# A change to a kernel

A Trainium2 kernel in Tile. Each change is traced through the code before it is run; then its result is given, and at the end why.

## The inputs

From the reference program:

~~~python
kernel_name = 'mk_conv_seq_d2_conv_nchw512_56f4fe'
~~~

The reference program's inputs, by name, type and shape:

~~~text
x: float32 [4, 512, 64, 64]
L0_conv_wq: float32 [512, 512]
L0_conv_wk: float32 [512, 512]
L0_conv_wv: float32 [512, 512]
L0_conv_dw_kernel: float32 [1536, 1, 5, 5]
L0_conv_pw_kernel: float32 [1536, 8, 1, 1]
L0_conv_proj_kernel: float32 [512, 1024, 1, 1]
L0_conv_bn_gamma: float32 [512]
L0_conv_bn_beta: float32 [512]
L0_conv_bn_mean: float32 [512]
L0_conv_bn_var: float32 [512]
L1_conv_w_branch: float32 [4, 128, 512]
L1_conv_b_branch: float32 [4, 128]
L1_conv_bn_gamma: float32 [4, 128]
L1_conv_bn_beta: float32 [4, 128]
L1_conv_w_att1: float32 [64, 512]
L1_conv_b_att1: float32 [64]
L1_conv_w_att2: float32 [512, 64]
L1_conv_b_att2: float32 [512]
L1_conv_w_fuse: float32 [512, 512]
L1_conv_b_fuse: float32 [512]
L1_conv_ln_gamma: float32 [512]
L1_conv_ln_beta: float32 [512]
~~~

## The kernel

This version passes the check below. Parts that the changes do not touch are left out, as marked.

~~~python
from contextlib import ExitStack
import concourse.bass as bass
import concourse.tile as tile
from concourse import mybir
from concourse.bass import ts
from concourse._compat import with_exitstack
F32 = mybir.dt.float32
AF = mybir.ActivationFunctionType
ALU = mybir.AluOpType
AX = mybir.AxisListType
B, C, H, W = 4, 512, 64, 64
N = H * W
P = 128
NCH = C // P
NG = 4
NJ = N // 512
WB = W + 2
KEY, VALUE, QUERY = range(3)
(V_BNG, V_BNB, V_BNM, V_BNV, V_BRB, V_BRG, V_BRBETA, V_ATT2, V_LNG, V_LNB, V_FB) = range(11)
NV = 11
ATT_EPS = 1e-15
BN0_EPS = 1e-5
BN1_SCALE = 1.0 / (1.0 + 1e-5) ** 0.5
SOBEL_EPS = 1e-8
LN_EPS = 1e-6
HB, WH = H // 2, W // 2
STRIPS = [(half, k) for half in range(2) for k in range(4)]
KV_ORDER = (1, 0, 2, 3, 4, 5, 6, 7)
Q_ORDER = (6, 7, 5, 4, 3, 2, 1, 0)
OUT_STRIPS = [(half, u, row) for half in range(2) for u in range(2) for row in range(2)]
BLOCKS = [(dx, dy) for dx in (0, -1, 1) for dy in (0, -1, 1)]
VROW = (W + 4) * 66
PATCH = 4 * 8 * 66
CONST = {}
_at = 0
for _name, _n in (("ident", P), ("bdmask", P), ("hmask", 32), ("spread", P), ("csum", P), ("jmask", 4), ("esel", 8)):
    CONST[_name] = slice(_at, _at + _n)
    _at += _n
NCONST = _at
SHARE_Y, SHARE_E, SHARE_F = 90.0, 450.0, 100.0
WAIT_Y, WAIT_E, WAIT_F = 32.0, 16.0, 26.0
FILL_Y, FILL_F = 6.9, 2.95
FILL_FIRST, FILL_ATT = 34.0, 18.0
ALONE = 10
FILL_EACH = ((NCH * NJ - ALONE) * FILL_Y + 40 * FILL_F - FILL_FIRST - FILL_ATT) / (4 * NJ // 2 - 1)
LEFT_E = 14.0
T_PROJ, T_TURN, T_SCORES, T_CONV, T_CORR, T_SMALL = 3.4, 0.5, 0.3, 9.6, 1.0, 0.9
WORK, VALS = 18, 3
def _span(d, n):
    return max(0, -d), n - max(0, d)
@with_exitstack
def conv_seq_kernel(
    ctx: ExitStack, tc, x, wqkv, dpk, wtab, proj, projc, pwk, bn0, consts, vec, watt1, batt1, watt2, wbr, wfuse, out
):
    nc = tc.nc
    const = ctx.enter_context(tc.tile_pool(name="const", bufs=1))
    small = ctx.enter_context(tc.tile_pool(name="small", bufs=2))
    psum = ctx.enter_context(tc.tile_pool(name="psum", bufs=4, space=bass.MemoryType.PSUM))
    dram = ctx.enter_context(tc.tile_pool(name="dram", bufs=2, space=bass.MemoryType.DRAM))
    front = ctx.enter_context(ExitStack())
    keep = front.enter_context(tc.tile_pool(name="keep", bufs=1))
    xst = front.enter_context(tc.tile_pool(name="xst", bufs=5))
    mini = front.enter_context(tc.tile_pool(name="mini", bufs=2))
    gw = front.enter_context(tc.tile_pool(name="gw", bufs=2))
    vals = front.enter_context(tc.tile_pool(name="vals", bufs=VALS))
    work = front.enter_context(tc.tile_pool(name="work", bufs=WORK))
    ctx.enter_context(tc.manual_schedule(engines={mybir.EngineType.PE}))
    def work_tile(name, n=512):
        return work.tile([P, 512], F32, tag="w", name=name)[:, :n]
    def ps_tile(name):
        return psum.tile([P, 512], F32, tag="ps", name=name)
    def quad_tiles(name):
        return [psum.tile([P, 512], F32, tag="quad", name=name) for _ in range(4)]
    def squares(ap):
        return ap.rearrange("p (b r x c) -> p r c x b", b=8, r=2, c=2)
    def every(ap, c):
        return ap.rearrange("p (n c) -> p c n", c=4)[:, c, :]
    def rows(ap, width=W):
        return ap.rearrange("p (r c) -> p r c", c=width)
    consts_sb = const.tile([P, NCONST], F32, name="consts_sb")
    table = {name: consts_sb[:, at] for name, at in CONST.items()}
    ident, bdmask, hmask, spread = table["ident"], table["bdmask"], table["hmask"], table["spread"]
    vec_sb = const.tile([P, NV, 4], F32, name="vec_sb")
    batt1_sb = const.tile([64, 1], F32, name="batt1_sb")
    def const_col(name, value):
        t = const.tile([P, 1], F32, name=name)
        nc.gpsimd.memset(t, value)
        return t
# ... lines 89 to 92 left out
    ones = const.tile([P, P], F32, name="ones")
    nc.gpsimd.memset(ones, 1.0)
    inps = {}
    for t in (KEY, QUERY):
        inps[t] = keep.tile([P, 4, HB + 2, WH], F32, name=f"inp{t}")
# ... lines 98 to 100 left out
    for n in range(3):
        vt = keep.tile([P, 4, 4, 33], F32, name=f"vt{n}")
        nc.gpsimd.memset(vt, 1.0)
        vts.append(vt)
    near = [dram.tile([2, H + 4, W + 4, 66], F32, name=f"near{n}", bufs=1) for n in range(2)]
    mixed = dram.tile([NG, P, C], F32, name="mixed", bufs=1)
    def near_border(v):
        zeros = vals.tile([P, PATCH], F32, name="zeros", tag="vals")
        nc.gpsimd.memset(zeros, 0.0)
        for at in (0, W + 2):
            for half in (v[0], v[1]):
                nc.sync.dma_start(
                    out=half[:, at : at + 2, :].rearrange("r x d -> r (x d)"), in_=zeros[0 : H + 4, 0:132]
                )
                nc.sync.dma_start(
                    out=half[at : at + 2, :, :].rearrange("r x d -> x r d"),
                    in_=zeros[0 : W + 4, 0:132].rearrange("p (r d) -> p r d", r=2),
                )
    inv0 = const.tile([P, 4], F32, name="inv0")
    shift0 = const.tile([P, 4], F32, name="shift0")
    inv0_row = const.tile([P, C], F32, name="inv0_row")
    scale1 = const.tile([P, 4], F32, name="scale1")
    shift1 = const.tile([P, 4], F32, name="shift1")
    fbias = const.tile([P, 4], F32, name="fbias")
# ... lines 125 to 142 left out
    def center_bias():
        fb_ps = ps_tile("fb_ps")
        nc.tensor.matmul(fb_ps[:, 0:4], lhsT=ones, rhs=vec_sb[:, V_FB, :], start=True, stop=True)
        fb_mean = const.tile([P, 1], F32, name="fb_mean")
        nc.vector.tensor_reduce(fb_mean, fb_ps[:, 0:4], AX.X, ALU.add)
        nc.vector.tensor_scalar(fb_mean, fb_mean, 1.0 / C, None, ALU.mult)
        nc.vector.tensor_scalar(fbias, vec_sb[:, V_FB, :], fb_mean, None, ALU.subtract)
    ys = [dram.tile([4, P, WB, WB], F32, name=f"y{n}", bufs=1) for n in range(2)]
    zero_row = const.tile([P, NCH, WB], F32, name="zero_row")
    nc.gpsimd.memset(zero_row, 0.0)
    def border(y):
        for r in (0, H + 1):
            nc.sync.dma_start(out=y[:, :, r, :].rearrange("c p w -> p c w"), in_=zero_row)
    xs = {}
    first = ExitStack()
    x_first = first.enter_context(tc.tile_pool(name="x_first", bufs=12, side="right"))
    class Group:
        def __init__(self, b, heads, cheads, folded, g):
            self.b, self.heads, self.cheads, self.folded, self.g = b, heads, cheads, folded, g
            self.near_dram = near[(NG * b + g) % 2]
            self.w, self.mat = {}, {}
            self.strip, self.rq, self.held, self.conv, self.near = {}, {}, {}, {}, {}
            self.nears = iter([(half, jp, b) for half in range(2) for jp in range(2) for b in range(2)])
        def load_w(self, t):
            self.w[t] = gw.tile([P, NCH, P], F32, name="w_sb", tag="w_sb", bufs=3)
            nc.sync.dma_start(out=self.w[t], in_=wqkv[self.g, t])
        def load_mat(self, t):
            dp = gw.tile([P, 4, 44], F32, name="dp_sb", tag="dp_sb", bufs=2)
            nc.sync.dma_start(out=dp, in_=dpk[self.g, t // QUERY])
            self.mat[t] = gw.tile([P, 4, 36, 8], F32, name="mat", tag="mat")
            nc.gpsimd.tensor_tensor(
                self.mat[t],
                dp[:, :, 0:36].unsqueeze(3).to_broadcast([P, 4, 36, 8]),
                dp[:, :, 36:44].unsqueeze(2).to_broadcast([P, 4, 36, 8]),
                ALU.mult,
            )
        def load_x(self, j):
            xs[self.b, j] = []
            for n in range(2):
                pool = x_first if self.b == 0 and j not in Q_ORDER[:2] else xst
                xt = pool.tile([P, 2, 512], F32, name="xt", tag="xt")
                nc.sync.dma_start(out=xt, in_=x[self.b, j, :, 2 * n : 2 * n + 2, :])
                xs[self.b, j] += [xt[:, 0, :], xt[:, 1, :]]
# ... lines 186 to 189 left out
            ps = ps_tile("proj")
# ... lines 191 to 196 left out
            s = work_tile("strip")
            nc.scalar.copy(s, ps)
            if t == QUERY:
                self.rq[j] = work_tile("rq")
# ... lines 201 to 207 left out
        def values(self, j):
            half, k = STRIPS[j]
            ps = ps_tile("val")
            for c in range(4):
                for n in range(NCH):
                    nc.tensor.matmul(
                        ps[:, ts(c, P)], lhsT=every(xs[self.b, j][n], c), rhs=self.w[VALUE][:, n, :],
                        start=(n == 0), stop=(n == NCH - 1),
                    )
            if self.b and j not in Q_ORDER[:2]:
                del xs[self.b, j]
            vt = vts[KV_ORDER.index(j) % 3]
            nc.vector.tensor_copy(
                vt.rearrange("p c q d -> p (c q) d")[:, :, 0:32], ps.rearrange("p (a d) -> p a d", d=32)
            )
            row, col = divmod(k, 2)
            for jp in range(2):
                nc.sync.dma_start(
                    out=self.near_dram[
                        jp, 2 + row + 32 * half : 2 + row + 32 * half + 32 : 2, 2 + col : 2 + col + W : 2, :
                    ].rearrange("r (x c) d -> r x c d", c=4),
                    in_=vt[:, :, 2 * jp : 2 * jp + 2, :].rearrange("p c q d -> p c (q d)"),
                )
        def turn(self, j):
            kt_ps = ps_tile("tr")
            for c in range(4):
                nc.tensor.transpose(kt_ps[:, ts(c, P)], every(self.strip[j], c), ident)
            kt = work_tile("kt")
            nc.scalar.activation(kt, kt_ps, AF.Relu)
            self.held[j] = kt, vts[KV_ORDER.index(j) % 3]
            del self.strip[j]
        def scores(self, j):
# ... lines 240 to 247 left out
            if j == KV_ORDER[0]:
                self.s = mini.tile([P, 33], F32, name="s_sb")
# ... lines 250 to 252 left out
            if j == KV_ORDER[-1]:
                self.ks = mini.tile([P, 32], F32, name="ks_sb")
                nc.vector.tensor_scalar(self.ks, hmask, self.s[:, 32:33], None, ALU.mult)
                self.sb = mini.tile([P, 4, 32], F32, name="sbd", bufs=1)
# ... lines 257 to 260 left out
        def fold_turn(self):
            t_ps = ps_tile("st")
            nc.tensor.transpose(t_ps[:, 0:P], self.sb.rearrange("p q d -> p (q d)"), ident)
            self.st = mini.tile([P, P], F32, name="stt", bufs=1)
            nc.scalar.copy(self.st, t_ps[:, 0:P])
            self.p = work_tile("p")
            nc.sync.dma_start(out=self.p, in_=proj[self.g])
        def fold(self):
            ps = ps_tile("fold")
            nc.tensor.matmul(ps, lhsT=self.st, rhs=self.p, start=True, stop=True)
            f = work_tile("f")
            nc.vector.tensor_mul(f, ps, inv0_row)
            nc.sync.dma_start(out=self.folded[0, :, self.g, :], in_=f)
        def invert(self, den):
            rec = work_tile("rec")
            nc.vector.tensor_scalar(rec, den, ATT_EPS, None, ALU.add)
            nc.vector.reciprocal(rec, rec)
            return rec
        def denominators(self, half):
            den = ps_tile("den")
            for k in range(4):
                nc.tensor.matmul(
                    den[32 * k : 32 * k + 32, :], lhsT=self.ks, rhs=self.rq[4 * half + k], start=True, stop=True
                )
            self.rec = self.invert(den)
        def spread_out(self, rec):
            banks = quad_tiles("over")
            for k in range(4):
                q = slice(32 * k, 32 * k + 32)
                nc.tensor.matmul(banks[k], lhsT=spread[q, :], rhs=rec[q, :], start=True, stop=True)
            return banks
        def divide(self, half):
            banks = self.spread_out(self.rec)
            for k in range(4):
                q = work_tile("q")
                nc.vector.tensor_mul(q, self.rq.pop(4 * half + k), banks[k])
                row, col = divmod(k, 2)
                nc.sync.dma_start(
                    out=self.heads[half, :, row, :, self.g, col, :].rearrange("u p x -> p u x"),
                    in_=q.rearrange("p (u x) -> p u x", u=2),
                )
        def convolve(self, t, half):
            banks = quad_tiles("cv")
            for n, (dx, dy) in enumerate(BLOCKS):
                c0, c1 = _span(dx, WH)
                at = 4 * (3 * (dx + 1) + dy + 1)
                r0 = 1 + 16 * half + dy
                for j in range(4):
                    for i in range(4):
                        q = slice(32 * i, 32 * i + 32)
                        nc.tensor.matmul(
                            rows(banks[i], WH)[32 * j : 32 * j + 32, :, c0:c1],
                            lhsT=self.mat[t][q, j, at : at + 4, :],
                            rhs=inps[t][q, j, r0 : r0 + 16, c0 + dx : c1 + dx],
                            start=(n == 0), stop=(n == len(BLOCKS) - 1),
                        )
            outs = []
            for i in range(4):
                o = work_tile("co")
                if t == KEY:
                    if half == 0 and i == 0:
                        self.ksum = mini.tile([P, 4, 4], F32, name="ksum")
                    for r in range(2):
                        nc.scalar.activation(
                            o.rearrange("p (r c x b) -> p r c x b", r=2, c=2, b=8)[:, r], squares(banks[i])[:, r],
                            AF.Relu, accum_out=self.ksum[:, 2 * half + r, i : i + 1],
                        )
                else:
                    nc.scalar.activation(o, banks[i], AF.Relu)
                outs.append(o)
            self.conv[t] = outs
        def conv_turn(self, half, i):
            kt_ps = ps_tile("ctr")
            for c in range(4):
                nc.tensor.transpose(kt_ps[:, ts(c, P)], self.conv[KEY][i][:, ts(c, P)], ident)
            kt = work_tile("ckt")
            nc.scalar.copy(kt, kt_ps)
            self.held["c", i] = kt
        def load_near(self, count):
            for _ in range(count):
                half, jp, b = at = next(self.nears, (None,) * 3)
                if half is not None:
                    self.near[at] = vals.tile([P, PATCH], F32, name="near", tag="vals")
                    for part in range(2):
                        v = self.near_dram[jp, 4 * (8 * half + b), 32 * part]
                        nc.sync.dma_start(
                            out=self.near[at][64 * part : 64 * part + 64, :],
                            in_=bass.AP(v.tensor, v.offset, [[4 * 66, 8], [VROW, 32], [1, 8 * 66]]),
                        )
        def correlate(self, half, jp, step):
            if step == 0:
                self.banks = [psum.tile([P, 512], F32, tag="quad", name="corr") for _ in range(2)]
            b, r = step // 2, step % 2
            v = self.near[half, jp, b].rearrange("p (r x d) -> p r x d", r=4, x=8)
            r0, r1 = (2 * r, 4) if b == 0 else (0, 2 + 2 * r)
            w0 = 4 * b + r0 - 2 * r
            for n in (2 * r, 2 * r + 1):
                c0 = 2 * (n % 2)
                for jj in range(2):
                    for i in range(4):
                        at = P * n + 32 * (2 * jp + jj)
                        nc.tensor.matmul(
                            self.banks[jj][32 * i : 32 * i + 32, 48 * w0 : 48 * (w0 + r1 - r0)],
                            lhsT=self.held["c", i][:, at : at + 32],
                            rhs=v[:, r0:r1, c0 : c0 + 6, 33 * jj + 8 * i : 33 * jj + 8 * i + 8],
                            start=(b == 0 and n == 0), stop=(b == 1 and n == 3),
                        )
            if step == 3:
                self.weigh(half, jp)
            if step % 2:
                del self.near[half, jp, b]
                self.load_near(1)
        def weigh(self, half, jp):
            if half == 0 and jp == 0:
                self.ct = mini.tile([P, 2, 4, 8], F32, name="ct", bufs=1)
            for n in range(2):
                w = work_tile("weighed", 288)
                nc.vector.tensor_mul(w, self.banks[n][:, 0:288], self.wtab[:, 2 * jp + n, :])
                nc.vector.tensor_reduce(
                    self.ct[:, half, 2 * jp + n, :], w.rearrange("p (a d) -> p d a", d=8), AX.X, ALU.add
                )
        def load_wtab(self):
            self.wtab = gw.tile([P, 4, 288], F32, name="wtab_sb", tag="wtab_sb", bufs=1)
            nc.sync.dma_start(out=self.wtab, in_=wtab[self.g])
        def load_pc(self):
            self.pc = work_tile("pc")
            if self.b:
                nc.sync.dma_start(out=self.pc, in_=mixed[self.g])
            else:
                self.rest = work_tile("projc")
                nc.sync.dma_start(out=self.rest, in_=projc[self.g])
                self.pw = mini.tile([P, 8], F32, name="pw")
                nc.sync.dma_start(out=self.pw, in_=pwk[self.g])
        def mix(self):
            if self.b:
                return
            pwb = mini.tile([P, 16, 8], F32, name="pwb", bufs=1)
            nc.vector.tensor_mul(
                pwb, bdmask.rearrange("p (h d) -> p h d", d=8), self.pw.unsqueeze(1).to_broadcast([P, 16, 8])
            )
            ps = ps_tile("mix")
            nc.tensor.matmul(ps, lhsT=pwb.rearrange("p h d -> p (h d)"), rhs=self.rest, start=True, stop=True)
            nc.scalar.copy(self.pc, ps)
            nc.sync.dma_start(out=mixed[self.g], in_=self.pc)
        def conv_sums(self):
            total = mini.tile([P, 4], F32, name="ktotal")
            nc.vector.tensor_reduce(total, self.ksum.rearrange("p a i -> p i a"), AX.X, ALU.add)
            ps = ps_tile("ksum_ps")
            nc.tensor.matmul(ps[:, 0:4], lhsT=table["csum"], rhs=total, start=True, stop=True)
            self.kc = mini.tile([P, 4, 32], F32, name="kc_sb", bufs=1)
            for i in range(4):
                nc.vector.tensor_scalar(self.kc[:, i, :], hmask, ps[:, i : i + 1], None, ALU.mult)
        def conv_weights(self):
            st = mini.tile([P, 4, 8], F32, name="cst", bufs=1)
            nc.vector.tensor_add(st, self.ct[:, 0], self.ct[:, 1])
            self.cst = mini.tile([P, 4, 4, 8], F32, name="cstw", bufs=1)
            nc.vector.tensor_mul(
                self.cst, st.unsqueeze(1).to_broadcast([P, 4, 4, 8]),
                table["jmask"].unsqueeze(2).unsqueeze(3).to_broadcast([P, 4, 4, 8]),
            )
        def conv_heads(self):
            ps = ps_tile("heads_ps")
            nc.tensor.matmul(
                ps[:, 0:8], lhsT=self.cst.rearrange("p i j d -> p (i j d)"), rhs=table["esel"], start=True, stop=True
            )
            self.csb = mini.tile([P, 16, 8], F32, name="csb", bufs=1)
            nc.vector.tensor_mul(
                self.csb, bdmask.rearrange("p (h e) -> p h e", e=8), ps[:, 0:8].unsqueeze(1).to_broadcast([P, 16, 8])
            )
        def conv_fold(self):
            ps = ps_tile("cfold")
            nc.tensor.matmul(ps, lhsT=self.csb.rearrange("p h e -> p (h e)"), rhs=self.pc, start=True, stop=True)
            self.pc = None
            f = work_tile("f")
            nc.vector.tensor_mul(f, ps, inv0_row)
            nc.sync.dma_start(out=self.folded[1, :, self.g, :], in_=f)
        def conv_denominators(self, half):
            den = ps_tile("cden")
            for i in range(4):
                nc.tensor.matmul(
                    den[32 * i : 32 * i + 32, :], lhsT=self.kc[:, i, :], rhs=self.conv[QUERY][i], start=True, stop=True
                )
            self.crec = self.invert(den)
        def conv_divide(self, half):
            banks = self.spread_out(self.crec)
            for i in range(4):
                q = work_tile("cq")
                nc.vector.tensor_mul(q, self.conv[QUERY][i], banks[i])
                nc.sync.dma_start(out=self.cheads[half, self.g, i], in_=q)
        def keys_and_values(self, before):
            def pj(t, j):
                return [(T_PROJ, lambda: self.project(KEY, KV_ORDER[j]) if t == KEY else self.values(KV_ORDER[j]))]
            def tr(j):
                return [(T_TURN, lambda: self.turn(KV_ORDER[j]))]
            def sc(j):
                return [(T_SCORES, lambda: self.scores(KV_ORDER[j]))]
            def q(method, *args):
                t = {"convolve": T_CONV, "correlate": T_CORR, "load_pc": 0.0}.get(method, T_SMALL)
                return [(t, lambda: getattr(before, method)(*args))] if before else []
            def co(jp, first):
                return q("correlate", 1, jp, first) + q("correlate", 1, jp, first + 1)
            return sum([
                pj(KEY, 0), q("conv_sums"), pj(VALUE, 0), q("divide", 0), pj(KEY, 1), pj(VALUE, 1), co(0, 0), tr(0),
                pj(KEY, 2), co(0, 2), pj(VALUE, 2), sc(0), tr(1), co(1, 0), pj(KEY, 3), co(1, 2), q("load_pc"), pj(VALUE, 3), sc(1), tr(2),
                q("convolve", QUERY, 0), pj(KEY, 4), q("mix"), q("conv_weights"), sc(2), tr(3), pj(VALUE, 4),
                q("conv_heads"), q("conv_denominators", 0), pj(KEY, 5), q("conv_fold"), q("conv_divide", 0), sc(3), tr(4),
# ... lines 467 to 470 left out
        def queries(self):
            def pj(j):
                return [(T_PROJ, lambda: self.project(QUERY, Q_ORDER[j]))]
            def cv(half):
                return [(T_CONV, lambda: self.convolve(KEY, half))]
            def ct(half, i):
                return [(T_TURN, lambda: self.conv_turn(half, i))]
            def co(jp, first):
                return [(T_CORR, lambda c=c: self.correlate(0, jp, c)) for c in (first, first + 1)]
            def own(method, *args):
                return [(T_SMALL, lambda: getattr(self, method)(*args))]
            return sum([
                pj(0), own("scores", KV_ORDER[6]), own("turn", KV_ORDER[7]), pj(1), cv(0), pj(2), own("scores", KV_ORDER[7]), ct(0, 0), ct(0, 1), pj(3),
                ct(0, 2), own("denominators", 1), ct(0, 3), own("fold_turn"), pj(4), own("divide", 1), pj(5), co(0, 0),
# ... lines 485 to 487 left out
    def project_out(b, heads, cheads, folded, side):
# ... lines 489 to 491 left out
        with ExitStack() as stack:
            pool = stack.enter_context(tc.tile_pool(name=f"Y{b}", bufs=1, side=side, reuse_waits="tile"))
            fold_sb = []
            for n in range(2):
                t = pool.tile([P, NG, C], F32, name=f"fold_sb{n}")
# ... lines 497 to 499 left out
            for n in range(2):
                t = pool.tile([P, 8, WB], F32, name=f"yt{n}")
# ... lines 502 to 504 left out
            def load(half, u, row):
                hd = []
                for g in range(2 * NG):
                    t = pool.tile([P, 512], F32, name="hd", tag="hd", bufs=11 if side == "right" else 10)
                    if g < NG:
                        nc.sync.dma_start(out=t, in_=heads[half, u, row, :, g].rearrange("p c x -> p (c x)"))
                    else:
                        for col in range(2):
                            nc.sync.dma_start(
                                out=t[:, ts(col, 256)],
                                in_=cheads[half, g - NG].rearrange("i (j m e) x -> m (i j) e x", j=4, m=4)[
                                    2 * row + col, :, :, ts(u, 256)
                                ],
                            )
                    hd.append(t)
                return hd
            def image(ap):
                return ap.rearrange("p (c r x) -> p r x c", c=2, r=8)
            for n, (half, u, row) in enumerate(OUT_STRIPS):
                hd = load(half, u, row)
                if n == 0:
                    yield WAIT_Y
                for c in range(NCH):
                    xr = pool.tile([P, 512], F32, name="xr", tag="xr", bufs=3)
                    j = 4 * half + 2 * row
                    nc.sync.dma_start(
                        out=xr.rearrange("p (c x) -> p c x", c=2),
                        in_=x[b, j : j + 2, :, c, 256 * u : 256 * u + 256].rearrange("c p x -> p c x"),
                    )
                    ps = ps_tile("yps")
                    for g in range(2 * NG):
# ... lines 536 to 538 left out
                        )
                    yt = yts[c % 2]
                    nc.vector.scalar_tensor_tensor(
                        yt[:, :, 1 : W + 1].rearrange("p r (x c) -> p r x c", c=2), image(ps),
                        shift0[:, c : c + 1], image(xr), ALU.add, ALU.add,
                    )
                    at = 1 + row + 16 * (2 * half + u)
                    nc.sync.dma_start(out=y[c, :, at : at + 15 : 2, :], in_=yt)
                    yield SHARE_Y / (NJ * NCH)
    def edge_branches(b, efs, pool_sb, side):
        y = ys[b % 2]
        with ExitStack() as stack:
            pool = stack.enter_context(tc.tile_pool(name=f"E{b}", bufs=2, side=side, reuse_waits="tile"))
            wbr_sb = pool.tile([P, 4, NCH, P], F32, name="wbr_sb", bufs=1)
# ... lines 553 to 559 left out
            def edges(u, pair):
                win = pool.tile([P, 2, (tall + 2) * WB], F32, name="win", tag="win")
# ... lines 562 to 568 left out
                maps = pool.tile([P, 4, 2, tall * WB], F32, name="maps", tag="maps", bufs=3)
                flat = maps.rearrange("p k c x -> p (k c x)")
                lap, sobel, grad = (maps[:, n, :, 0:run] for n in (0, 2, 3))
                dv = pool.tile([P, 2, 2, tall * WB], F32, name="dv", tag="dv", bufs=1)
# ... lines 573 to 579 left out
                nc.vector.tensor_add(lap, mid[:, :, 0:run], mid[:, :, 2 : run + 2])
                nc.vector.scalar_tensor_tensor(lap, mid[:, :, 1 : run + 1], -6.0, lap, ALU.mult, ALU.add)
                nc.vector.tensor_add(lap, lap, smooth[:, :, 1 : run + 1])
                lap2 = pool.tile([P, 2, run], F32, name="lap2", tag="lap2", bufs=1)
                nc.scalar.activation(lap2, lap, AF.Square)
                first, second = (
                    maps[:, n : n + 2].rearrange("p k c x -> p (k c) x")[:, :, 0:run] for n in (0, 2)
                )
# ... lines 588 to 596 left out
            def product(ps, k, c, maps):
                nc.tensor.matmul(
                    rows(ps), lhsT=wbr_sb[:, k, c, :], rhs=rows(maps[:, slot[k], c % 2, :], WB)[:, :, 0:W],
                    start=(c == 0), stop=(c == NCH - 1),
                )
            def store(u, ks, parts):
                o = pool.tile([P, 2, wide], F32, name="ef_o", tag="ef_o")
                for n, k in enumerate(ks):
                    nc.scalar.activation(
                        o[:, n, :], parts[n], AF.Gelu,
                        bias=shift1[:, k : k + 1], scale=scale1[:, k : k + 1], accum_out=pool_sb[:, k, u : u + 1],
                    )
                at, step = wide * u % 512, ks[1] - ks[0]
                nc.scalar.dma_start(out=efs[wide * u // 512][:, ks[0] : ks[1] + 1 : step, at : at + wide], in_=o)
            def branches(u, ks, maps):
                bank = ps_tile("br")
                parts = [bank[:, 0:wide], bank[:, wide : 2 * wide]]
                for n, k in enumerate(ks):
                    for c in range(NCH):
                        product(parts[n], k, c, maps[c // 2])
                store(u, ks, parts)
# ... lines 618 to 647 left out
    def fuse_out(b, efs, pool_sb, side):
        y = ys[b % 2]
        with ExitStack() as stack:
            pool = stack.enter_context(tc.tile_pool(name=f"F{b}", bufs=2, side=side, reuse_waits="tile"))
            wf_sb = pool.tile([P, NCH, C], F32, name="wf_sb", bufs=1)
            nc.sync.dma_start(out=wf_sb, in_=wfuse)
            watt1_sb = pool.tile([P, NCH, 64], F32, name="watt1_sb", tag="sq", bufs=3)
            nc.sync.dma_start(out=watt1_sb, in_=watt1)
            watt2_sb = pool.tile([64, C], F32, name="watt2_sb", tag="sq", bufs=3)
            nc.sync.dma_start(out=watt2_sb, in_=watt2)
            wf_mean = small.tile([P, NCH], F32, name="wf_mean")
            nc.vector.tensor_reduce(wf_mean, wf_sb, AX.X, ALU.add)
            nc.vector.tensor_scalar(wf_mean, wf_mean, 1.0 / C, None, ALU.mult)
            yield 0.0
            pooled = small.tile([P, 4], F32, name="pooled")
# ... lines 663 to 671 left out
            hid = small.tile([64, 1], F32, name="hid")
# ... lines 673 to 677 left out
            att = small.tile([P, 4], F32, name="att")
# ... lines 679 to 684 left out
            yield 8.0
            share = SHARE_F / (NJ * 5)
            late = b >= B - 2
            pieces = [(j, 0, 512) for j in range(NJ)]
            if b == B - 1:
                pieces[-1:] = [(NJ - 1, 0, 256), (NJ - 1, 256, 512)]
            def fuse(c, ef, zs, total, n):
                ps = ps_tile("zps")[:, :n]
                for k in range(4):
                    nc.tensor.matmul(ps, lhsT=wf_sb[:, k, ts(c, P)], rhs=ef[k], start=(k == 0), stop=(k == 3))
                sq = total if c == 0 else pool.tile([P, 512], F32, name="sq", tag="sq", bufs=3)[:, :n]
                nc.scalar.activation(sq, ps, AF.Square, bias=fbias[:, c : c + 1])
                z = pool.tile([P, 512], F32, name="z", tag="z", bufs=8 if late else 6)[:, :n]
                if b == B - 2:
# ... lines 699 to 704 left out
            def norm(piece, zs, total):
# ... lines 706 to 709 left out
                rstd = pool.tile([P, 512], F32, name="rstd", tag="rstd", bufs=1)[:, :n]
# ... lines 711 to 713 left out
                for c in range(NCH):
                    z = zs[c]
                    yr = pool.tile([P, 8 * WB], F32, name="yr", tag="yr")[:, : high * WB]
# ... lines 717 to 726 left out
            for piece in pieces + [None]:
                if piece:
                    j, first, end = piece
                    n = end - first
                    ef = []
                    for k in range(4):
                        t = pool.tile([P, 512], F32, name="ef", tag="ef", bufs=8)[:, :n]
                        nc.sync.dma_start(out=t, in_=efs[j][:, k, first:end])
                        ef.append(t)
                    zs = []
                    total = pool.tile([P, 512], F32, name="total", tag="total")[:, :n]
# ... lines 738 to 754 left out
    def stages(b, heads, cheads, folded, side="right"):
        efs = [dram.tile([P, 4, 512], F32, name=f"ef{j}") for j in range(NJ)]
        pool_sb = small.tile([P, 4, 2 * NJ if side == "right" else NJ], F32, name="pool_sb")
        return [
            project_out(b, heads, cheads, folded, side), edge_branches(b, efs, pool_sb, side),
            fuse_out(b, efs, pool_sb, side),
        ]
    groups = []
    for b in range(B):
        heads = dram.tile([2, 2, 2, P, NG, 2, 256], F32, name="heads")
        cheads = dram.tile([2, NG, 4, P, 512], F32, name="cheads")
        folded = dram.tile([2, P, NG, C], F32, name="folded")
        groups += [Group(b, heads, cheads, folded, g) for g in range(NG)]
    behind, due = [], [0.0]
    def advance(share):
        due[0] += share
        while behind and due[0] > 0:
            step = next(behind[0], None)
            if step is None:
                behind.pop(0)
            else:
                due[0] -= step
        if not behind:
            due[0] = 0.0
    def run(steps):
        for t, step in steps:
            step()
            advance(t * pace)
# ... lines 783 to 811 left out
    for method, args in (
        ("load_pc", ()), ("conv_sums", ()), *(("correlate", (1, 0, c)) for c in range(4)), ("divide", (0,)),
        *(("correlate", (1, 1, c)) for c in range(4)), ("convolve", (QUERY, 0)), ("mix", ()), ("conv_weights", ()),
        ("conv_denominators", (0,)), ("conv_heads", ()), ("conv_fold", ()), ("conv_divide", (0,)),
        ("convolve", (QUERY, 1)), ("conv_denominators", (1,)), ("conv_divide", (1,)),
# ... lines 817 to 832 left out
    def fill(much):
        nonlocal spent, given
        given += much
        while rest and spent < given:
            spent += FILL_Y if rest[0] is projected else FILL_F
            if next(rest[0], None) is None:
                if rest.pop(0) is projected:
                    next(fused)
# ... lines 841 to 846 left out
    for _ in range(3):
# ... lines 848 to 850 left out
        for _ in stage:
            pass
def kernel(**inputs):
# ... lines 854 to 858 left out
    wqkv = np.concatenate([a["L0_conv_wq"], a["L0_conv_wk"], a["L0_conv_wv"]], axis=0)
    wqkv = wqkv[order]
    wqkv = wqkv.reshape(NG, 3, P, NCH, P).transpose(0, 1, 4, 3, 2)
    dw = a["L0_conv_dw_kernel"].reshape(3 * C, 5, 5)[order].reshape(NG, 3, 4, 4, 8, 5, 5)
    dwk = np.zeros((NG, 3, 4, 8, 2, 2, 4, 3, 3, 2, 2), dw.dtype)
    for at in np.ndindex(2, 2, 3, 3, 2, 2):
        row, col, dx, dy, m_row, m_col = at
# ... lines 866 to 870 left out
    pwk = pw.transpose(0, 1, 3, 5, 2, 4)[:, [KEY, QUERY]]
    pwk = np.broadcast_to(pwk[:, :, :, :, None], (NG, 2, 4, 8, 4, 4, 8))
    pwk = pwk.reshape(NG, 2, P, 4, 8)
    dpk = np.concatenate([dwk, pwk], axis=4)
    wtab = np.zeros((NG, 4, 2, 2, 8, 4, 6, 6, 8), dw.dtype)
# ... lines 876 to 879 left out
    wtab = wtab.reshape(NG, P, 4, 288)
    pwv = pw[:, VALUE].transpose(0, 2, 1, 3, 4).reshape(NG, P, 8)
    proj = a["L0_conv_proj_kernel"].reshape(C, 2 * NG, P).transpose(1, 2, 0)
    projc = proj[NG:].reshape(NG, 4, 4, 8, C).transpose(0, 2, 1, 3, 4).reshape(NG, P, C)
    bn0 = np.stack([a["L0_conv_bn_gamma"], a["L0_conv_bn_var"]])
    bn0 = np.broadcast_to(bn0[:, None], (2, P, C))
# ... lines 886 to 903 left out
    vec = np.stack([a[n].reshape(4, P) for n in names]).transpose(2, 0, 1)
    arrays = {
        "x": a["x"].reshape(B, NCH, P, 2, 16, 2, WH, 2).transpose(0, 3, 5, 7, 2, 1, 4, 6).reshape(B, NJ, P, NCH, 512),
        "wqkv": wqkv,
        "dpk": dpk,
        "wtab": wtab,
        "proj": proj[:NG],
        "projc": projc,
# ... lines 912 to 923 left out
    for name, v in arrays.items():
        v = np.ascontiguousarray(v)
        sent[f"in_{name}"] = v
        args.append(nc.dram_tensor(f"in_{name}", v.shape, mybir.dt.from_np(v.dtype), kind="ExternalInput").ap())
    args.append(nc.dram_tensor("out_0", (B, NCH, P, N), F32, kind="ExternalOutput").ap())
# ... lines 929 to 933 left out
~~~

## The check

Each version is built for the chip and then run in the instruction-level simulator with its race detector on. The run must end, and the outputs must be finite and agree with the reference within bounds. A version can fail by a data race, a semaphore race, a deadlock, NaN or inf, wrong values, a read of memory that it has not written, or a refusal by the build. The simulator fills memory that was never written with NaN and refuses most reads of bytes that still belong to an earlier tile. Tile gives a tile its slot at its first write; tiles of one tag take their slots in the order in which the code first writes them, while other ready work may be reordered; a deadlock over slots is found when the kernel is built.

## Change 1, to the kernel above

~~~diff
--- before.py
+++ after.py
@@ -29,8 +29,8 @@
 Q_ORDER = (6, 7, 5, 4, 3, 2, 1, 0)
 OUT_STRIPS = [(half, u, row) for half in range(2) for u in range(2) for row in range(2)]
 BLOCKS = [(dx, dy) for dx in (0, -1, 1) for dy in (0, -1, 1)]
-VROW = (W + 4) * 66
-PATCH = 4 * 8 * 66
+PIX = 4 * 33
+PATCH = 4 * 8 * PIX
 CONST = {}
 _at = 0
 for _name, _n in (("ident", P), ("bdmask", P), ("hmask", 32), ("spread", P), ("csum", P), ("jmask", 4), ("esel", 8)):
@@ -45,12 +45,12 @@
 FILL_EACH = ((NCH * NJ - ALONE) * FILL_Y + 40 * FILL_F - FILL_FIRST - FILL_ATT) / (4 * NJ // 2 - 1)
 LEFT_E = 14.0
 T_PROJ, T_TURN, T_SCORES, T_CONV, T_CORR, T_SMALL = 3.4, 0.5, 0.3, 9.6, 1.0, 0.9
-WORK, VALS = 18, 3
+WORK, VALS = 17, 2
 def _span(d, n):
     return max(0, -d), n - max(0, d)
 @with_exitstack
 def conv_seq_kernel(
-    ctx: ExitStack, tc, x, wqkv, dpk, wtab, proj, projc, pwk, bn0, consts, vec, watt1, batt1, watt2, wbr, wfuse, out
+    ctx: ExitStack, tc, x, xrow, wqkv, dpk, wtab, proj, projc, pwk, bn0, consts, vec, watt1, batt1, watt2, wbr, wfuse, out
 ):
     nc = tc.nc
     const = ctx.enter_context(tc.tile_pool(name="const", bufs=1))
@@ -73,8 +73,6 @@
         return [psum.tile([P, 512], F32, tag="quad", name=name) for _ in range(4)]
     def squares(ap):
         return ap.rearrange("p (b r x c) -> p r c x b", b=8, r=2, c=2)
-    def every(ap, c):
-        return ap.rearrange("p (n c) -> p c n", c=4)[:, c, :]
     def rows(ap, width=W):
         return ap.rearrange("p (r c) -> p r c", c=width)
     consts_sb = const.tile([P, NCONST], F32, name="consts_sb")
@@ -102,19 +100,15 @@
         vt = keep.tile([P, 4, 4, 33], F32, name=f"vt{n}")
         nc.gpsimd.memset(vt, 1.0)
         vts.append(vt)
-    near = [dram.tile([2, H + 4, W + 4, 66], F32, name=f"near{n}", bufs=1) for n in range(2)]
+    near = [dram.tile([H + 4, W + 4, PIX], F32, name=f"near{n}", bufs=1) for n in range(2)]
     mixed = dram.tile([NG, P, C], F32, name="mixed", bufs=1)
     def near_border(v):
         zeros = vals.tile([P, PATCH], F32, name="zeros", tag="vals")
         nc.gpsimd.memset(zeros, 0.0)
         for at in (0, W + 2):
-            for half in (v[0], v[1]):
+            for ap in (v[:, at : at + 2, :], v[at : at + 2, :, :].rearrange("r x d -> x r d")):
                 nc.sync.dma_start(
-                    out=half[:, at : at + 2, :].rearrange("r x d -> r (x d)"), in_=zeros[0 : H + 4, 0:132]
-                )
-                nc.sync.dma_start(
-                    out=half[at : at + 2, :, :].rearrange("r x d -> x r d"),
-                    in_=zeros[0 : W + 4, 0:132].rearrange("p (r d) -> p r d", r=2),
+                    out=ap, in_=zeros[0 : H + 4, 0 : 2 * PIX].rearrange("p (n d) -> p n d", n=2)
                 )
     inv0 = const.tile([P, 4], F32, name="inv0")
     shift0 = const.tile([P, 4], F32, name="shift0")
@@ -161,8 +155,8 @@
             self.b, self.heads, self.cheads, self.folded, self.g = b, heads, cheads, folded, g
             self.near_dram = near[(NG * b + g) % 2]
             self.w, self.mat = {}, {}
-            self.strip, self.rq, self.held, self.conv, self.near = {}, {}, {}, {}, {}
-            self.nears = iter([(half, jp, b) for half in range(2) for jp in range(2) for b in range(2)])
+            self.strip, self.rq, self.held, self.conv, self.near, self.banks = {}, {}, {}, {}, {}, {}
+            self.nears = iter([(half, b) for half in range(2) for b in range(2)])
         def load_w(self, t):
             self.w[t] = gw.tile([P, NCH, P], F32, name="w_sb", tag="w_sb", bufs=3)
             nc.sync.dma_start(out=self.w[t], in_=wqkv[self.g, t])
@@ -211,7 +205,7 @@
             for c in range(4):
                 for n in range(NCH):
                     nc.tensor.matmul(
-                        ps[:, ts(c, P)], lhsT=every(xs[self.b, j][n], c), rhs=self.w[VALUE][:, n, :],
+                        ps[:, ts(c, P)], lhsT=xs[self.b, j][n][:, ts(c, P)], rhs=self.w[VALUE][:, n, :],
                         start=(n == 0), stop=(n == NCH - 1),
                     )
             if self.b and j not in Q_ORDER[:2]:
@@ -221,17 +215,16 @@
                 vt.rearrange("p c q d -> p (c q) d")[:, :, 0:32], ps.rearrange("p (a d) -> p a d", d=32)
             )
             row, col = divmod(k, 2)
-            for jp in range(2):
+            for y in range(4):
+                at = 2 + row + 2 * y + 32 * half
                 nc.sync.dma_start(
-                    out=self.near_dram[
-                        jp, 2 + row + 32 * half : 2 + row + 32 * half + 32 : 2, 2 + col : 2 + col + W : 2, :
-                    ].rearrange("r (x c) d -> r x c d", c=4),
-                    in_=vt[:, :, 2 * jp : 2 * jp + 2, :].rearrange("p c q d -> p c (q d)"),
+                    out=self.near_dram[at : at + 25 : 8, 2 + col : 2 + col + W : 2, :].rearrange("c x d -> x c d"),
+                    in_=vt[32 * y : 32 * y + 32].rearrange("p c q d -> p c (q d)"),
                 )
         def turn(self, j):
             kt_ps = ps_tile("tr")
             for c in range(4):
-                nc.tensor.transpose(kt_ps[:, ts(c, P)], every(self.strip[j], c), ident)
+                nc.tensor.transpose(kt_ps[:, ts(c, P)], self.strip[j][:, ts(c, P)], ident)
             kt = work_tile("kt")
             nc.scalar.activation(kt, kt_ps, AF.Relu)
             self.held[j] = kt, vts[KV_ORDER.index(j) % 3]
@@ -338,20 +331,20 @@
             self.held["c", i] = kt
         def load_near(self, count):
             for _ in range(count):
-                half, jp, b = at = next(self.nears, (None,) * 3)
+                half, b = at = next(self.nears, (None,) * 2)
                 if half is not None:
                     self.near[at] = vals.tile([P, PATCH], F32, name="near", tag="vals")
                     for part in range(2):
-                        v = self.near_dram[jp, 4 * (8 * half + b), 32 * part]
+                        v = self.near_dram[4 * (8 * half + b), 32 * part]
                         nc.sync.dma_start(
                             out=self.near[at][64 * part : 64 * part + 64, :],
-                            in_=bass.AP(v.tensor, v.offset, [[4 * 66, 8], [VROW, 32], [1, 8 * 66]]),
+                            in_=bass.AP(v.tensor, v.offset, [[4 * PIX, 8], [(W + 4) * PIX, 32], [1, 8 * PIX]]),
                         )
-        def correlate(self, half, jp, step):
-            if step == 0:
-                self.banks = [psum.tile([P, 512], F32, tag="quad", name="corr") for _ in range(2)]
-            b, r = step // 2, step % 2
-            v = self.near[half, jp, b].rearrange("p (r x d) -> p r x d", r=4, x=8)
+        def correlate(self, half, b, step):
+            jp, r = divmod(step, 2)
+            if b == 0 and r == 0:
+                self.banks[jp] = [psum.tile([P, 512], F32, tag="quad", name="corr") for _ in range(2)]
+            v = self.near[half, b].rearrange("p (r x d) -> p r x d", r=4, x=8)
             r0, r1 = (2 * r, 4) if b == 0 else (0, 2 + 2 * r)
             w0 = 4 * b + r0 - 2 * r
             for n in (2 * r, 2 * r + 1):
@@ -360,22 +353,22 @@
                     for i in range(4):
                         at = P * n + 32 * (2 * jp + jj)
                         nc.tensor.matmul(
-                            self.banks[jj][32 * i : 32 * i + 32, 48 * w0 : 48 * (w0 + r1 - r0)],
+                            self.banks[jp][jj][32 * i : 32 * i + 32, 48 * w0 : 48 * (w0 + r1 - r0)],
                             lhsT=self.held["c", i][:, at : at + 32],
-                            rhs=v[:, r0:r1, c0 : c0 + 6, 33 * jj + 8 * i : 33 * jj + 8 * i + 8],
+                            rhs=v[:, r0:r1, c0 : c0 + 6, 33 * (2 * jp + jj) + 8 * i : 33 * (2 * jp + jj) + 8 * i + 8],
                             start=(b == 0 and n == 0), stop=(b == 1 and n == 3),
                         )
+            if b == 1 and r == 1:
+                self.weigh(half, jp)
             if step == 3:
-                self.weigh(half, jp)
-            if step % 2:
-                del self.near[half, jp, b]
+                del self.near[half, b]
                 self.load_near(1)
         def weigh(self, half, jp):
             if half == 0 and jp == 0:
                 self.ct = mini.tile([P, 2, 4, 8], F32, name="ct", bufs=1)
             for n in range(2):
                 w = work_tile("weighed", 288)
-                nc.vector.tensor_mul(w, self.banks[n][:, 0:288], self.wtab[:, 2 * jp + n, :])
+                nc.vector.tensor_mul(w, self.banks[jp][n][:, 0:288], self.wtab[:, 2 * jp + n, :])
                 nc.vector.tensor_reduce(
                     self.ct[:, half, 2 * jp + n, :], w.rearrange("p (a d) -> p d a", d=8), AX.X, ALU.add
                 )
@@ -457,8 +450,8 @@
             def q(method, *args):
                 t = {"convolve": T_CONV, "correlate": T_CORR, "load_pc": 0.0}.get(method, T_SMALL)
                 return [(t, lambda: getattr(before, method)(*args))] if before else []
-            def co(jp, first):
-                return q("correlate", 1, jp, first) + q("correlate", 1, jp, first + 1)
+            def co(b, first):
+                return q("correlate", 1, b, first) + q("correlate", 1, b, first + 1)
             return sum([
                 pj(KEY, 0), q("conv_sums"), pj(VALUE, 0), q("divide", 0), pj(KEY, 1), pj(VALUE, 1), co(0, 0), tr(0),
                 pj(KEY, 2), co(0, 2), pj(VALUE, 2), sc(0), tr(1), co(1, 0), pj(KEY, 3), co(1, 2), q("load_pc"), pj(VALUE, 3), sc(1), tr(2),
@@ -475,8 +468,8 @@
                 return [(T_CONV, lambda: self.convolve(KEY, half))]
             def ct(half, i):
                 return [(T_TURN, lambda: self.conv_turn(half, i))]
-            def co(jp, first):
-                return [(T_CORR, lambda c=c: self.correlate(0, jp, c)) for c in (first, first + 1)]
+            def co(b, first):
+                return [(T_CORR, lambda c=c: self.correlate(0, b, c)) for c in (first, first + 1)]
             def own(method, *args):
                 return [(T_SMALL, lambda: getattr(self, method)(*args))]
             return sum([
@@ -518,19 +511,13 @@
                             )
                     hd.append(t)
                 return hd
-            def image(ap):
-                return ap.rearrange("p (c r x) -> p r x c", c=2, r=8)
             for n, (half, u, row) in enumerate(OUT_STRIPS):
                 hd = load(half, u, row)
                 if n == 0:
                     yield WAIT_Y
                 for c in range(NCH):
                     xr = pool.tile([P, 512], F32, name="xr", tag="xr", bufs=3)
-                    j = 4 * half + 2 * row
-                    nc.sync.dma_start(
-                        out=xr.rearrange("p (c x) -> p c x", c=2),
-                        in_=x[b, j : j + 2, :, c, 256 * u : 256 * u + 256].rearrange("c p x -> p c x"),
-                    )
+                    nc.sync.dma_start(out=xr, in_=xrow[b, n, :, c, :])
                     ps = ps_tile("yps")
                     for g in range(2 * NG):
                         nc.tensor.matmul(
@@ -539,8 +526,9 @@
                         )
                     yt = yts[c % 2]
                     nc.vector.scalar_tensor_tensor(
-                        yt[:, :, 1 : W + 1].rearrange("p r (x c) -> p r x c", c=2), image(ps),
-                        shift0[:, c : c + 1], image(xr), ALU.add, ALU.add,
+                        yt[:, :, 1 : W + 1].rearrange("p r (x c) -> p r x c", c=2),
+                        ps.rearrange("p (c r x) -> p r x c", c=2, r=8), shift0[:, c : c + 1],
+                        xr.rearrange("p (r x c) -> p r x c", c=2, r=8), ALU.add, ALU.add,
                     )
                     at = 1 + row + 16 * (2 * half + u)
                     nc.sync.dma_start(out=y[c, :, at : at + 15 : 2, :], in_=yt)
@@ -580,7 +568,7 @@
                 nc.vector.tensor_add(lap, mid[:, :, 0:run], mid[:, :, 2 : run + 2])
                 nc.vector.scalar_tensor_tensor(lap, mid[:, :, 1 : run + 1], -6.0, lap, ALU.mult, ALU.add)
                 nc.vector.tensor_add(lap, lap, smooth[:, :, 1 : run + 1])
-                lap2 = pool.tile([P, 2, run], F32, name="lap2", tag="lap2", bufs=1)
+                lap2 = win[:, :, 0:run]
                 nc.scalar.activation(lap2, lap, AF.Square)
                 first, second = (
                     maps[:, n : n + 2].rearrange("p k c x -> p (k c) x")[:, :, 0:run] for n in (0, 2)
@@ -649,11 +637,12 @@
         y = ys[b % 2]
         with ExitStack() as stack:
             pool = stack.enter_context(tc.tile_pool(name=f"F{b}", bufs=2, side=side, reuse_waits="tile"))
+            late = b >= B - 2
             wf_sb = pool.tile([P, NCH, C], F32, name="wf_sb", bufs=1)
             nc.sync.dma_start(out=wf_sb, in_=wfuse)
-            watt1_sb = pool.tile([P, NCH, 64], F32, name="watt1_sb", tag="sq", bufs=3)
+            watt1_sb = pool.tile([P, NCH, 64], F32, name="watt1_sb", tag="sq", bufs=3 if late else 2)
             nc.sync.dma_start(out=watt1_sb, in_=watt1)
-            watt2_sb = pool.tile([64, C], F32, name="watt2_sb", tag="sq", bufs=3)
+            watt2_sb = pool.tile([64, C], F32, name="watt2_sb", tag="sq", bufs=3 if late else 2)
             nc.sync.dma_start(out=watt2_sb, in_=watt2)
             wf_mean = small.tile([P, NCH], F32, name="wf_mean")
             nc.vector.tensor_reduce(wf_mean, wf_sb, AX.X, ALU.add)
@@ -684,7 +673,6 @@
                 )
             yield 8.0
             share = SHARE_F / (NJ * 5)
-            late = b >= B - 2
             pieces = [(j, 0, 512) for j in range(NJ)]
             if b == B - 1:
                 pieces[-1:] = [(NJ - 1, 0, 256), (NJ - 1, 256, 512)]
@@ -692,7 +680,7 @@
                 ps = ps_tile("zps")[:, :n]
                 for k in range(4):
                     nc.tensor.matmul(ps, lhsT=wf_sb[:, k, ts(c, P)], rhs=ef[k], start=(k == 0), stop=(k == 3))
-                sq = total if c == 0 else pool.tile([P, 512], F32, name="sq", tag="sq", bufs=3)[:, :n]
+                sq = total if c == 0 else pool.tile([P, 512], F32, name="sq", tag="sq", bufs=3 if late else 2)[:, :n]
                 nc.scalar.activation(sq, ps, AF.Square, bias=fbias[:, c : c + 1])
                 z = pool.tile([P, 512], F32, name="z", tag="z", bufs=8 if late else 6)[:, :n]
                 if b == B - 2:
@@ -730,7 +718,7 @@
                     n = end - first
                     ef = []
                     for k in range(4):
-                        t = pool.tile([P, 512], F32, name="ef", tag="ef", bufs=8)[:, :n]
+                        t = pool.tile([P, 512], F32, name="ef", tag="ef", bufs=8 if late else 7)[:, :n]
                         nc.sync.dma_start(out=t, in_=efs[j][:, k, first:end])
                         ef.append(t)
                     zs = []
@@ -810,7 +798,7 @@
             first.close()
     last = groups[-1]
     for method, args in (
-        ("load_pc", ()), ("conv_sums", ()), *(("correlate", (1, 0, c)) for c in range(4)), ("divide", (0,)),
+        ("load_pc", ()), ("conv_sums", ()), ("divide", (0,)), *(("correlate", (1, 0, c)) for c in range(4)),
         *(("correlate", (1, 1, c)) for c in range(4)), ("convolve", (QUERY, 0)), ("mix", ()), ("conv_weights", ()),
         ("conv_denominators", (0,)), ("conv_heads", ()), ("conv_fold", ()), ("conv_divide", (0,)),
         ("convolve", (QUERY, 1)), ("conv_denominators", (1,)), ("conv_divide", (1,)),
@@ -904,6 +892,7 @@
     vec = np.stack([a[n].reshape(4, P) for n in names]).transpose(2, 0, 1)
     arrays = {
         "x": a["x"].reshape(B, NCH, P, 2, 16, 2, WH, 2).transpose(0, 3, 5, 7, 2, 1, 4, 6).reshape(B, NJ, P, NCH, 512),
+        "xrow": a["x"].reshape(B, NCH, P, 4, 8, 2, W).transpose(0, 3, 5, 2, 1, 4, 6).reshape(B, NJ, P, NCH, 512),
         "wqkv": wqkv,
         "dpk": dpk,
         "wtab": wtab,
~~~

### Trace

1. Hunks in order.
 - Constants: `PIX = 132`, `PATCH = 4224`, `VROW` goes, `WORK` 18→17, `VALS` 3→2. New argument `xrow`; `every` goes.
 - `near` becomes `[68, 68, 132]`; `near_border` writes both edges through one loop.
 - `Group`: `banks` is a dict, `nears` has 4 entries.
 - `values`/`turn`: contiguous `ts(c, P)` columns, four stores by `y`.
 - `load_near`, `correlate`, `weigh`: key `(half, b)`, four `quad` tiles at once, order jp inside b; `co` renamed to match.
 - `project_out`: `xr` from `xrow`, new views. `edges`: `lap2` aliases `win`.
 - `fuse_out`: `late` moves up, `sq` 2 and `ef` 7 when not late.
 - Tail: `divide` moves before the correlates. Host: `xrow`.

2. Pixel order in `values`. A strip is 16 rows by 32 columns. The slice `ts(c, P)` takes columns 128c to 128c+127, so partition p holds row 4c + p//32, column p%32. The store for y uses partitions 32y..32y+31 and rows `at : at + 25 : 8`, which are at, at+8, at+16, at+24. Image row 2(4c+y) is 8c+2y, and `at` holds 2y, so c matches. For y=0, half=0, row=0: rows 2, 10, 18, 26. For y=3, half=1, row=1: 41, 49, 57, 65, inside 68. Columns 3..65 by 2 are 32. Out `[32, 4, 132]`, in `[32, 4, 132]`. Partitions are in dim 0 only. Equal.

3. Do keys and values still contract over the same pixels? `turn` transposes `self.strip[j][:, ts(c, P)]`, giving partition p the pixel of `vt` partition p, same c. The body of `scores` is left out, but a per-c sum over pixels is unaffected by a permutation common to both. Every partition and c of `vt` is written at columns 0:32, with column 32 kept at 1.0 by the memset.

4. Borders. `v[:, at:at+2, :]` is [68, 2, 132]; the other view is x r d, also [68, 2, 132]; the source is 264 columns of `zeros` split in two. Rows and columns 0,1,66,67 are zeroed; the interior 2..65 comes from eight strips. No byte of a patch is unwritten. The calls to `near_border` are left out.

5. `load_near`. Base row 4(8·half + b): 0, 4, 32, 36; the last row is 36+31 = 67. Columns 32·part + 28 + 8 reach 68. Source 8·32·1056 = 270336 elements; destination 64·4224 = 270336. Destination partition is xb·8 + row group, each with 4 rows of 8 pixels of 132. The view `(r x d)` with r=4, x=8 gives d=132. The row step (W+4)·PIX is right for the new tile. Closes.

6. `correlate` indices. The old patch for jp held q = 2jp and 2jp+1; the new one holds four, and the offset is `33 * (2 * jp + jj) + 8 * i`, at most 99+24+8 = 131 ≤ 132. Column writes per jp: b0 r0 0:192 (start at n=0), b0 r1 0:96, b1 r0 192:288, b1 r1 96:288. All 288 columns read by `weigh` are written. Order within each jp is as before: b0r0, b0r1, b1r0, b1r1.

7. Do the starts of jp=1 clear the sums of jp=0? The Trainium skill's PSUM page says `first_mm` clears its bank in the quadrants written. `banks[0]` and `banks[1]` are four separate tiles, each a full 2 KiB bank, and within a tile the four i lie in different quadrants. No clash.

8. PSUM slots: `ps` 4 + `quad` 4 = 8 banks. With all four quad slots held from step 2 of b=0 until `weigh` in b=1, another quad user in between would lock up. `keys_and_values`: `divide` 0, then co(0,0), co(0,2), co(1,0), co(1,2), then `convolve` QUERY; none lies between. Tail: the old list had `divide` between the two correlate runs; the new one puts it before them, so it closes. `queries`: `divide` 1 precedes co(0,0); the remainder is left out and cannot be judged. `divide` needs `self.rec`, and no printed step between its old and new tail places rewrites `rec`.

9. `weigh` order. At b=1: step 1 weighs jp=0, step 3 weighs jp=1. `self.ct` is made at half 0, jp 0, first. `conv_weights` comes after both halves. Key `(half, b)` is deleted only at step 3, after jp=1 has read it. `held["c", i]` is rewritten by `conv_turn(1, i)`, whose place is left out.

10. `vals` with 2 slots: (0,0) and (0,1) occupy both; after correlate(0,0,3) the first is released and (1,0) loads, and so on; the fourth load follows (0,1,3). The matmuls that each load waits on are already written. The initial `load_near` call is left out. Zero tiles are freed by their DMAs. For `work` at 17: rough peak in `queries` is rq 4, co 4, ckt 4, rec 1, strip and kt 2, p 1, about 16. Tight but not over on the printed part.

11. Is `xrow` the same image? H = (4, 8, 2), transposed to B, 4, 2, P, NCH, 8, W; flattened n = 2(2·half+u)+row, the order of `OUT_STRIPS`. Row is 16(2half+u)+2r+row, the row `y` receives. `xr` splits to r=8, x=32, c=2, matching `yt` and `ps`. The array order (x, xrow) matches the signature. One PSUM input only, `ps`.

12. `lap2 = win[:, :, 0:run]`: the write fits in (tall+2)·WB. The printed reads of `mid` and `smooth` for `lap` come before it. Whether the lines after read `win` again is left out. `smooth` is combined with −6·mid, the form of a separable sum, consistent with `dv` holding it, but this cannot be shown.

13. `sq` at 2 holds `watt1_sb` and `watt2_sb` together. `ef` at 7 covers the 4 in use plus 3 ahead; the eighth waits for earlier matmuls. `late` is defined before its first use.

14. Space, in bytes per partition.
 - keep 34816+6336 = 41152; xst 20480; mini 832+3456 = 4288; gw 6144+1408+9216+4608 = 21376; vals 33792; work 34816. Front 155904.
 - const about 2224+176+4+512+80+2048+4+1056 = 6104; small about 616.
 - Right side: Y is 16384+4224+22528+6144 = 49280. F not late is 8192+4096+12288+14336+2048+4224+4096 = 49280. `x_first` is 49152. E, taking tall=4 from 256-wide parts: 8192+6336+25344+4224+4096 = 48192, plus any left-out tile.
 - Sum 155904+6104+616+49280 = 211904 against about 212,800: about 900 left for left-out constants and padding. A late F is 57472 and did not fit beside the old front (149504+6720+57472 = 213696), so it opens after the front closes.

15. Weighing. Layout, indices, accumulation and host array all close by arithmetic. Open are the left-out parts of `queries`, the later reads in `edges`, and about 0.9 KiB of space. The riskiest new access is the four-bank hold in `correlate`; the reordered tail, which puts `("divide", (0,))` ahead of the correlates, closes it where printed. The forecast is a pass.

Verdict before the run: it passes the check (chance of passing: 82 in 100).

### Result

The version passed the check. It also gave the right result on a Trainium2 chip.

## Why change 1 passed

A near version deadlocked:

~~~text
DeadlockException: Deadlock detected!
Tile over_34094 (needed by I-34098, InstMatmult from kernel.py::283) is waiting for a slot of tag 'quad' of pool 'psum' (bufs=4); all of that tag's slots are held by corr_33993, corr_33994, corr_34040, corr_34041.
Tile win_34499 (needed by I-34500, InstDMACopy from kernel.py::550) is waiting for a slot of tag 'win' (without tag= or offset=, a tile's tag is its name) of pool 'E2' (bufs=2); all of that tag's slots are held by win_34392, win_34412.
[cut]
~~~

From that version to this one (the hunks that bear on the fault; 5 others are left out):

~~~diff
--- before.py
+++ after.py
@@ -799,5 +799,5 @@
     last = groups[-1]
     for method, args in (
-        ("load_pc", ()), ("conv_sums", ()), *(("correlate", (1, 0, c)) for c in range(4)), ("divide", (0,)),
+        ("load_pc", ()), ("conv_sums", ()), ("divide", (0,)), *(("correlate", (1, 0, c)) for c in range(4)),
         *(("correlate", (1, 1, c)) for c in range(4)), ("convolve", (QUERY, 0)), ("mix", ()), ("conv_weights", ()),
         ("conv_denominators", (0,)), ("conv_heads", ()), ("conv_fold", ()), ("conv_divide", (0,)),
~~~

The easiest place to break was the `quad` tag: four slots, and a waiting tile holds up everything behind it on the hand-ordered PE. Before the change, `correlate` took two banks per `jp` and `weigh` read them at step 3. The old tail could therefore run `divide` between the two runs of four steps.

Now `if b == 0 and r == 0:` takes two banks at step 0 and two more at step 2. All four stay held until `weigh(half, jp)` runs at `b == 1`. `divide` calls `spread_out`, which asks `quad_tiles("over")` for four more.

The near version kept `*(("correlate", (1, 0, c)) for c in range(4)), ("divide", (0,))`. Its message names that state: `over_34094` waits on tag `quad`, held by `corr_33993`, `corr_33994`, `corr_34040`, `corr_34041`. The later correlates that would free them stand behind `divide`. The `win_34499` wait in the same report is likely a consequence; the cut text does not show it.

This version puts `("divide", (0,))` before the first correlate. In the printed part of `keys_and_values`, `q("divide", 0)` already precedes `co(0, 0)`. The rule comes from the code's `tag="quad"` with `bufs=4` and from the message. Both runs support it.

The trace in hindsight. The forecast was right. Step 8 decided it: four held banks, and no printed quad user between the correlate runs. Recounted: 155904 for the front, 211904 before left-out constants and padding, about 900 left for them; rows end at 67, and columns 0:288 are covered. Steps 3, 4, 8, 9, 10, 12 and 14 leaned on left-out lines. The `work` peak of about 16 in step 10 and the remark on `smooth` in step 12 were guesses. The pass settles that 17 `work` slots and two `vals` slots suffice, that the space fits, that the hidden part of `queries` does not lock the banks, and that overwriting `win` with `lap2` does not spoil a needed value. The chip run also gave the right result.

To carry over. When a reordered loop holds accumulator banks across a longer run of steps, count the slots of that tag held at each step, and check every call placed inside the run, in each schedule list including the tail, for another user of the tag.
